# A change to a kernel

A Trainium2 kernel in Tile for eight cores. Each change is traced through the code before it is run; then its result is given, and at the end why.

## The inputs

From the reference program:

~~~python
kernel_name = 'mk_prb_d1_jaxref_r8_2254c7'
~~~

The reference program's inputs, by name, type and shape, before any split over the cores:

~~~text
L0_attn_x: bfloat16 [2, 1024, 512]
L0_attn_wq_a: bfloat16 [192, 512]
L0_attn_q_norm_w: bfloat16 [192]
L0_attn_wq_b: bfloat16 [6144, 192]
L0_attn_wkv_a: bfloat16 [128, 512]
L0_attn_kv_norm_w: bfloat16 [64]
L0_attn_wkv_b: bfloat16 [8192, 64]
L0_attn_wo: bfloat16 [512, 4096]
L0_ffn_w12: bfloat16 [1024, 512]
L0_ffn_b12: bfloat16 [1024]
L0_ffn_w3: bfloat16 [512, 512]
L0_ffn_b3: bfloat16 [512]
~~~

## The kernel

This version passes the check below.

~~~python
from collections import deque
import numpy as np
import ml_dtypes
import concourse.bass as bass
from concourse import mybir
BF = mybir.dt.bfloat16
F16 = mybir.dt.float16
F32 = mybir.dt.float32
AF = mybir.ActivationFunctionType
ALU = mybir.AluOpType
ET = mybir.EngineType
G8 = [list(range(8))]
C8 = ("core_a", "core_b", "hbm")
def input_shard_spec():
    return {
        "L0_attn_x": ("core_a", None, None),
        "L0_attn_wq_b": (C8, None),
        "L0_attn_wkv_b": (C8, None),
        "L0_attn_wo": (None, C8),
        "L0_ffn_w12": (C8, None),
        "L0_ffn_w3": (C8, None),
    }
def _tables():
    bf = ml_dtypes.bfloat16
    ident = np.eye(128, dtype=np.float32)
    perm = np.zeros((128, 128), np.float32)
    for hh in range(2):
        for i in range(32):
            for two in range(2):
                perm[hh * 64 + 2 * i + two, hh * 64 + two * 32 + i] = 1
    swap = np.zeros((128, 128), np.float32)
    swap[np.arange(128) ^ 32, np.arange(128)] = 1
    const = np.concatenate([ident, perm, swap], axis=1).astype(bf)
    freqs = (1.0 / 10000.0 ** (np.arange(0, 64, 2, dtype=np.float32) / np.float32(64))).astype(np.float32)
    tabk = np.zeros((4, 128, 128), np.float32)
    tabq = np.zeros((4, 128, 512), np.float32)
    mask = np.zeros((4, 128, 128), np.float32)
    p = np.arange(128)
    for j in range(4):
        tok = 4 * np.arange(256) + j
        ang = (tok[None, :].astype(np.float32) * freqs[p % 32][:, None]).astype(np.float32)
        sign = np.where((p % 64) < 32, -1.0, 1.0)[:, None]
        tabq[j, :, 0:256] = np.cos(ang)
        tabq[j, :, 256:512] = np.sin(ang) * sign
        for i in range(2):
            t = (512 * i + 4 * p + j)[:, None].astype(np.float32)
            a = (t * freqs[None, :]).astype(np.float32)
            tabk[j, :, 32 * i:32 * i + 32] = np.cos(a)
            tabk[j, :, 64 + 32 * i:96 + 32 * i] = np.sin(a)
        key = 4 * (p % 32) + p // 32
        ok = (key[:, None] <= (4 * np.arange(32) + j)[None, :]).astype(np.float32)
        mask[j] = np.tile(ok, (1, 4))
    col = np.arange(1024)
    tok = 128 * (col // 128) + 4 * (col % 32) + (col % 128) // 32
    thr = np.zeros((4, 128, 32), np.float32)
    for j in range(4):
        thr[j] = 128 * (np.arange(32) % 8)[None, :] + (4 * (p % 32) + j)[:, None]
    return const, tabk, tabq.astype(np.float16), mask.astype(bf), tok.astype(np.float32)[None, :], thr
def kernel(tc, ins, outs):
    nc = tc.nc
    out = outs[0]
    x = ins["L0_attn_x"]
    const_np, tabk_np, tabq_np, mask_np, tok_np, thr_np = _tables()
    const_d = nc.inline_tensor(const_np, name="const_tab")
    tabk_d = nc.inline_tensor(tabk_np, name="ropek_tab")
    tabq_d = nc.inline_tensor(tabq_np, name="ropeq_tab")
    tok_d = nc.inline_tensor(tok_np, name="tok_tab")
    thr_d = nc.inline_tensor(thr_np, name="thr_tab")
    mask_d = nc.inline_tensor(mask_np, name="mask_tab")
    with (
        tc.sbuf_pool(name="sb", bufs=1) as sb,
        tc.sbuf_pool(name="wk", bufs=2) as wk,
        tc.sbuf_pool(name="pt", bufs=6) as pt,
        tc.psum_pool(name="ps", bufs=1) as ps,
    ):
        def S_tile(shape, dt, name):
            return ps.tile(shape, dt, tag="S", bufs=3, name=name)
        def M_tile(shape, dt, name):
            return ps.tile(shape, dt, tag="M", bufs=2, name=name)
        W1all = sb.tile([128, 2, 8, 512], BF, name="W1all")
        kall = sb.tile([128, 8, 256], BF, name="kall")
        fall = sb.tile([128, 8, 768], BF, name="fall")
        oall = sb.tile([128, 2, 8, 512], BF, name="oall")
        og = sb.tile([128, 8 * 1026], BF, name="og")
        ogr = sb.tile([128, 8, 1024], BF, name="redo_og")
        def row(ap):
            return ap.rearrange("j p f -> p (j f)")
        cst = sb.tile([128, 384], BF, name="cst")
        wqn = sb.tile([128, 4, 192], BF, name="wqn")
        wkvb = sb.tile([128, 8, 64], BF, name="wkvb")
        wqp = sb.tile([64, 4, 192], BF, name="wqp")
        wkva = sb.tile([128, 512], BF, name="wkva")
        wqa = sb.tile([96, 2, 512], BF, name="wqa")
        w12 = sb.tile([128, 512], BF, name="w12")
        w3 = sb.tile([64, 512], BF, name="w3")
        xq = sb.tile([128, 2, 512], BF, name="xq")
        tabk = sb.tile([128, 128], F32, name="tabk")
        tabq = sb.tile([128, 512], F16, name="tabq")
        mask = sb.tile([128, 128], BF, name="mask")
        wo = sb.tile([128, 4, 512], BF, name="wo")
        kvw = sb.tile([128, 64], BF, name="kvw")
        b3 = sb.tile([128, 512], BF, name="b3")
        qnw_b = sb.tile([96, 2], BF, name="qnw_b")
        b12_b = sb.tile([128, 8], BF, name="b12_b")
        wqb = ins["L0_attn_wq_b"].rearrange("(h d) k -> d h k", h=4)
        man = tc.manual_schedule(engines={ET.PE, ET.Activation, ET.DVE, ET.Pool, ET.SP})
        col = tc.collective(replica_groups=G8, shared_outs=[W1all[:], kall[:], fall[:], oall[:], og[:], ogr[:]], sems=10, stream="w")
        ident, perm_p, perm_s = cst[:, 0:128], cst[:, 128:256], cst[:, 256:384]
        epsq = sb.tile([128, 2], F32, name="epsq")
        wd = sb.tile([128, 512], BF, name="wd")
        Cv = sb.tile([128, 8, 65], BF, name="Cv")
        def rstd_of(dst, var, eps, mul, n):
            t = wk.tile([128, n], F32, tag="rs_t", name="rs_t")
            nc.scalar.activation(out=t[:], in_=var, func=AF.Ln, scale=mul, bias=epsq[:, eps:eps + 1])
            nc.scalar.activation(out=dst, in_=t[:], func=AF.Exp, scale=-0.5)
        with man, col as cc:
            j_sp = nc.sync.partition_id() % 4
            b_dve = nc.vector.partition_id() // 4
            nc.gpsimd.memset(wd[:], 0.0)
            nc.gpsimd.memset(epsq[:, 0:1], 1e-5)
            nc.gpsimd.memset(epsq[:, 1:2], 1e-6)
            nc.gpsimd.memset(Cv[:, :, 64:65], 1.0)
            xs = x[0].rearrange("(i p j) h -> p i j h", p=128, j=4)
            nc.scalar.dma_start(out=cst[:], in_=const_d[:, :])
            nc.scalar.dma_start(out=wkva[:], in_=ins["L0_attn_wkv_a"][:, :])
            nc.scalar.dma_start(out=wqn[:], in_=wqb[0:128])
            nc.sync.dma_start(out=xq[:], in_=xs[:, :, bass.ds(j_sp, 1), :].rearrange("p i j h -> p i (j h)"))
            nc.scalar.dma_start(out=wkvb[:], in_=ins["L0_attn_wkv_b"].rearrange("(h d) c -> d h c", d=128))
            nc.scalar.preload_act_table_set("natural_log_exp_and_others")
            nc.sync.dma_start(out=wqa[:], in_=ins["L0_attn_wq_a"].rearrange("(k p) h -> p k h", p=96))
            nc.sync.dma_start(out=wqp[:], in_=wqb[128:192])
            nc.sync.dma_start(out=tabk[:], in_=row(tabk_d[bass.ds(j_sp, 1), :, :]))
            nc.sync.dma_start(out=kvw[:], in_=ins["L0_attn_kv_norm_w"].rearrange("(o c) -> o c", o=1).to_broadcast([128, 64]))
            nc.sync.dma_start(out=qnw_b[:], in_=ins["L0_attn_q_norm_w"].rearrange("(k p) -> p k", p=96))
            nc.sync.dma_start(out=tabq[:], in_=row(tabq_d[bass.ds(j_sp, 1), :, :]))
            nc.sync.dma_start(out=mask[:], in_=row(mask_d[bass.ds(j_sp, 1), :, :]))
            nc.sync.dma_start(out=w12[:], in_=ins["L0_ffn_w12"][:, :])
            nc.sync.dma_start(out=w3[:], in_=ins["L0_ffn_w3"][:, :])
            def late_loads():
                nc.vector.tensor_copy(out=wo[0:1, 0, 0:1], in_=kpay[0:1, 0:1])
                nc.sync.dma_start(out=wo[:], in_=ins["L0_attn_wo"].rearrange("(n p) d -> p n d", p=128))
                nc.sync.dma_start(out=b12_b[:], in_=ins["L0_ffn_b12"].rearrange("(r p) -> p r", p=128))
                nc.sync.dma_start(out=b3[:], in_=ins["L0_ffn_b3"].rearrange("(o c) -> o c", o=1).to_broadcast([128, 512]))
            s_w1, s_k, s_f, s_o, s_g = cc.sems[0:2], cc.sems[2], cc.sems[3], cc.sems[4:6], cc.sems[6:10]
            def send(dst, src, sem):
                inc = cc.remote_dma_broadcast_einops(dst, src, remote_sem=sem, repeat="R p f -> S p R f")
                cc.wait_inc(sem, inc, acquire=[dst])
            def bank(tag, shape, dt, name):
                return ps.tile(shape, dt, tag=tag, bufs=1, name=name)
            wps = bank("pv1", [128, 512], F32, "wps")
            def spin(n, w=512):
                for _ in range(n):
                    nc.tensor.matmul(wps[:, 0:w], wd[:, 0:128], wd[:, 0:w], start=True, stop=True)
            spin(6)
            wkvaT = sb.tile([128, 4, 128], BF, name="wkvaT")
            pst = S_tile([128, 4, 128], BF, "wkvaT_ps")
            for kc in range(4):
                nc.tensor.transpose(pst[:, kc, :], wkva[:, 128 * kc:128 * kc + 128], ident)
            nc.scalar.copy(out=wkvaT[:], in_=pst[:])
            st = sb.tile([128, 2, 6], F32, name="st")
            mv = sb.tile([128, 2, 2], F32, name="mv")
            for i in range(2):
                nc.vector.bn_stats(out=st[:, i, :], in_=xq[:, i, :])
                nc.vector.bn_aggr(out=mv[:, i, :], in_=st[:, i, :])
            rs = sb.tile([128, 2], F32, name="rs")
            rstd_of(rs[:], mv[:, :, 1], 0, 1.0, 2)
            xn = sb.tile([128, 2, 512], BF, name="xn")
            for i in range(2):
                nc.vector.tensor_scalar(out=xn[:, i, :], in0=xq[:, i, :], scalar1=mv[:, i, 0:1], scalar2=rs[:, i:i + 1],
                                        op0=ALU.subtract, op1=ALU.mult)
            W1 = sb.tile([96, 2, 2, 2, 128], BF, name="W1")
            spin(3)
            wqaT = sb.tile([128, 4, 192], BF, name="wqaT")
            pst = bank("acc", [128, 4, 192], BF, "wqaT_ps")
            qcps = S_tile([96, 2, 2, 2, 64], F32, "qc_ps")
            for p in range(2):
                for kh in range(2):
                    for hh in range(2):
                        h = 2 * p + hh
                        nc.tensor.matmul(qcps[:, p, kh, 1 - hh, :], wqn[:, h, 96 * kh:96 * kh + 96], wkvb[:, 2 * h, :],
                                         start=True, stop=True)
            spin(2, 256)
            for kc in range(4):
                for kh in range(2):
                    nc.tensor.transpose(pst[:, kc, 96 * kh:96 * kh + 96], wqa[:, kh, 128 * kc:128 * kc + 128], ident[0:96, 0:96])
            nc.scalar.copy(out=wqaT[:], in_=pst[:])
            peps = S_tile([96, 2, 2, 2, 64], BF, "pe_ps")
            for h in range(4):
                for kh in range(2):
                    nc.tensor.transpose(peps[:, h // 2, kh, h % 2, :], wqp[:, h, 96 * kh:96 * kh + 96], perm_p[0:64, 0:64])
            def w1_send(p):
                send(W1all[0:96, p], W1[:, p].rearrange("a t k c -> a (t k c)"), s_w1[p])
            xT = sb.tile([128, 4, 256], BF, name="xT")
            for i in range(2):
                px = M_tile([128, 4, 128], BF, "xT_ps")
                for kc in range(4):
                    nc.tensor.transpose(px[:, kc, :], xn[:, i, 128 * kc:128 * kc + 128], ident)
                if i == 0:
                    nc.scalar.copy(out=xT[:, :, 0:128], in_=px[:])
                else:
                    nc.vector.tensor_copy(out=xT[:, :, 128:256], in_=px[:])
            nc.scalar.copy(out=W1[:, :, 0].rearrange("a p k c -> a p (k c)"), in_=qcps[:].rearrange("a p k h c -> a p (k h c)"))
            nc.vector.tensor_copy(out=W1[:, 0, 1], in_=peps[:, 0].rearrange("a k h c -> a k (h c)"))
            w1_send(0)
            kvps = bank("pv0", [128, 2, 128], F32, "kv_ps")
            spin(2)
            for i in range(2):
                for kc in range(4):
                    nc.tensor.matmul(kvps[:, i, :], xT[:, kc, 128 * i:128 * i + 128], wkvaT[:, kc, :], start=kc == 0, stop=kc == 3)
            qaps = S_tile([128, 2, 192], F32, "qa_ps")
            for i in range(2):
                for kc in range(4):
                    nc.tensor.matmul(qaps[:, i, :], xT[:, kc, 128 * i:128 * i + 128], wqaT[:, kc, :], start=kc == 0, stop=kc == 3)
            spin(3)
            ssq = sb.tile([128, 2], F32, name="kssq")
            junk = sb.tile([128, 192], F32, name="junk")
            for i in range(2):
                nc.scalar.activation(out=junk[:, 0:64], in_=kvps[:, i, 0:64], func=AF.Square, accum_out=ssq[:, i:i + 1])
            kcat = sb.tile([128, 2, 128], BF, name="kcat")
            kpay = sb.tile([128, 256], BF, name="kpay")
            pe = kvps[:, :, 64:128].rearrange("p i (f two) -> p two i f", two=2)
            ck = tabk[:, 0:64].rearrange("p (i f) -> p i f", i=2)
            sk = tabk[:, 64:128].rearrange("p (i f) -> p i f", i=2)
            rt = sb.tile([128, 4, 2, 32], F32, name="rt")
            nc.vector.tensor_tensor(out=rt[:, 0], in0=pe[:, 0], in1=ck, op=ALU.mult)
            nc.vector.tensor_tensor(out=rt[:, 1], in0=pe[:, 1], in1=sk, op=ALU.mult)
            krs = sb.tile([128, 2], F32, name="krs")
            rstd_of(krs[:], ssq[:], 1, 1.0 / 64, 2)
            qssq = sb.tile([128, 2], F32, name="qssq")
            for i in range(2):
                nc.scalar.activation(out=junk[:], in_=qaps[:, i, :], func=AF.Square, accum_out=qssq[:, i:i + 1])
            qrs = sb.tile([128, 2], F32, name="qrs")
            rstd_of(qrs[:], qssq[:], 1, 1.0 / 192, 2)
            nc.vector.tensor_tensor(out=rt[:, 2], in0=pe[:, 0], in1=sk, op=ALU.mult)
            nc.vector.tensor_tensor(out=rt[:, 3], in0=pe[:, 1], in1=ck, op=ALU.mult)
            nc.vector.tensor_tensor(out=kcat[:, :, 0:32], in0=rt[:, 0], in1=rt[:, 1], op=ALU.subtract)
            nc.vector.tensor_tensor(out=kcat[:, :, 32:64], in0=rt[:, 2], in1=rt[:, 3], op=ALU.add)
            kTps = S_tile([128, 256], BF, "kT_ps")
            for i in range(2):
                nc.vector.scalar_tensor_tensor(out=kcat[:, i, 64:128], in0=kvps[:, i, 0:64], scalar=krs[:, i:i + 1], in1=kvw[:],
                                               op0=ALU.mult, op1=ALU.mult)
            for i in range(2):
                nc.tensor.transpose(kTps[:, 128 * i:128 * i + 128], kcat[:, i, :], ident)
            nc.scalar.preload_act_table_set("exp_and_others")
            nc.vector.tensor_copy(out=kpay[:], in_=kTps[:])
            send(kall[:], kpay[:], s_k)
            qan = sb.tile([128, 2, 192], BF, name="qan")
            for i in range(2):
                nc.vector.tensor_scalar(out=qan[:, i, :], in0=qaps[:, i, :], scalar1=qrs[:, i:i + 1], scalar2=None, op0=ALU.mult)
            qnw = sb.tile([96, 2], F32, name="qnw")
            nc.vector.tensor_copy(out=qnw[:], in_=qnw_b[:])
            qaT = sb.tile([96, 2, 256], BF, name="qaT")
            qTps = [S_tile([96, 256], BF, f"qT_ps{kh}") for kh in range(2)]
            for kh in range(2):
                for i in range(2):
                    nc.tensor.transpose(qTps[kh][:, 128 * i:128 * i + 128], qan[:, i, 96 * kh:96 * kh + 96], ident)
            fpay = sb.tile([128, 768], BF, name="fpay")
            pst = bank("acc", [128, 768], BF, "f_ps")
            for kc in range(4):
                nc.tensor.transpose(pst[:, 128 * kc:128 * kc + 128], w12[:, 128 * kc:128 * kc + 128], ident)
            for mc in range(4):
                nc.tensor.transpose(pst[:, 512 + 64 * mc:576 + 64 * mc], w3[:, 128 * mc:128 * mc + 128], ident[0:64, 0:64])
            nc.vector.tensor_scalar(out=qaT[:, 0, :], in0=qTps[0][:], scalar1=qnw[:, 0:1], scalar2=None, op0=ALU.mult)
            nc.scalar.activation(out=qaT[:, 1, :], in_=qTps[1][:], func=AF.Copy, scale=qnw[:, 1:2])
            nc.vector.tensor_copy(out=W1[:, 1, 1], in_=peps[:, 1].rearrange("a k h c -> a k (h c)"))
            w1_send(1)
            late_loads()
            nc.scalar.copy(out=fpay[:], in_=pst[:])
            send(fall[:], fpay[:], s_f)
            QA_all = sb.tile([128, 4, 8, 4, 32], BF, name="QA_all")
            QB_all = sb.tile([128, 4, 8, 4, 32], BF, name="QB_all")
            QAs = [QA_all[:, sp] for sp in range(4)]
            QBs = [QB_all[:, sp] for sp in range(4)]
            cosq = tabq[:, 0:256].unsqueeze(1).to_broadcast([128, 2, 256])
            sinq = tabq[:, 256:512].unsqueeze(1).to_broadcast([128, 2, 256])
            raws, sws = [], []
            def qp_mm(sp, half, ty, alloc):
                p, u = sp // 2, sp % 2
                pq = alloc([128, 2, 256], F32, f"q{ty}_ps")
                for rr in range(2):
                    r = 4 * u + 2 * half + rr
                    for kh in range(2):
                        nc.tensor.matmul(pq[:, rr, :], W1all[0:96, p, r, ty * 256 + kh * 128:ty * 256 + kh * 128 + 128],
                                         qaT[:, kh, :], start=kh == 0, stop=kh == 1)
                return pq
            def qv(t, lo, half):
                return t[lo:lo + 64, :, 2 * half:2 * half + 2, :].rearrange("p g h m -> p h g m")
            def sv(t, lo):
                return t[lo:lo + 64].rearrange("p h (g m) -> p h g m", m=32)
            def qc_evict(sp, half, pqc):
                nc.scalar.copy(out=qv(QBs[sp], 0, half), in_=sv(pqc, 0))
                if sp == 0:
                    nc.scalar.copy(out=qv(QAs[sp], 64, half), in_=sv(pqc, 64))
                else:
                    nc.vector.tensor_copy(out=qv(QAs[sp], 64, half), in_=sv(pqc, 64))
            def rope_cos(raw, eng):
                t1 = wk.tile([128, 2, 256], BF, tag="t1", bufs=6, name="t1")
                eng.tensor_tensor(out=t1[:], in0=raw[:], in1=cosq, op=ALU.mult)
                return t1
            def rope(sp, half, t1, swp):
                t2 = wk.tile([128, 2, 256], BF, tag="t2", name="t2")
                nc.vector.tensor_tensor(out=t2[:], in0=swp, in1=sinq, op=ALU.mult)
                nc.vector.tensor_tensor(out=qv(QAs[sp], 0, half), in0=sv(t1, 0), in1=sv(t2, 0), op=ALU.add)
                nc.gpsimd.tensor_tensor(out=qv(QBs[sp], 64, half), in0=sv(t1, 64), in1=sv(t2, 64), op=ALU.add)
            def qproj_pe(sp, half, pq=None):
                if pq is None:
                    pq = qp_mm(sp, half, 1, E_tile)
                raw = wk.tile([128, 2, 256], BF, tag="raw", bufs=6, name="raw")
                swp = wk.tile([128, 2, 256], BF, tag="swp", bufs=6, name="swp")
                if half:
                    nc.vector.tensor_copy(out=raw[:], in_=pq[:])
                else:
                    nc.scalar.copy(out=raw[:], in_=pq[:])
                for a in range(4):
                    b = a ^ 1
                    nc.sync.dma_start(out=swp[32 * a:32 * a + 32], in_=raw[32 * b:32 * b + 32])
                t1 = rope_cos(raw, nc.gpsimd)
                unfinished.add((sp, half))
                def finish():
                    unfinished.discard((sp, half))
                    rope(sp, half, t1, swp[:])
                push(0, finish, at=now[0] + 7)
            def qproj_c(sp, half, pq=None):
                qc_evict(sp, half, pq or qp_mm(sp, half, 0, E_tile))
            fillers = deque()
            now = [0]
            unfinished = set()
            def push(cost, fn, *args, at=0, ready=lambda: True):
                fillers.append((at, cost, lambda: fn(*args), ready))
            def next_filler(step, credit):
                for f in fillers:
                    if f[0] <= step and (f[1] == 0 or credit > 0) and f[3]():
                        fillers.remove(f)
                        return f
                return None
            n_early = [0]
            def E_tile(shape, dt, name):
                n_early[0] += 1
                if n_early[0] % 3 == 0 and now[0] < 24:
                    return bank("acc", shape, dt, name)
                return M_tile(shape, dt, name)
            def send_o(p):
                send(oall[:, p], opay[:, p, :], s_o[p])
            KA = sb.tile([128, 8, 4, 32], BF, name="KA")
            KB = sb.tile([128, 8, 4, 32], BF, name="KB")
            def k_select(K, flip):
                for lo, hi in (((0, 128),) if not flip else ((0, 64), (64, 128))):
                    src = (lo + 64 * flip) % 128
                    nc.vector.tensor_copy(out=K[lo:hi].rearrange("p k j m -> p j k m"),
                                          in_=kall[src:src + hi - lo, bass.ds(b_dve * 4, 4), :].rearrange("p j (k m) -> p j k m", m=32))
            pqs = {}
            def swapped(half):
                sws.append(bank(("pv0", "acc")[half], [128, 512], F32, "sw_ps"))
                nc.tensor.matmul(sws[half][:], perm_s, raws[half][:].rearrange("p r f -> p (r f)"), start=True, stop=True)
            for half in range(2):
                pqs[half] = qp_mm(0, half, 1, M_tile)
            for half in range(2):
                raws.append(wk.tile([128, 2, 256], BF, tag="raw", bufs=6, name="raw"))
                nc.scalar.copy(out=raws[half][:], in_=pqs[half][:])
            swapped(0)
            pqs[2] = qp_mm(0, 0, 0, S_tile)
            swapped(1)
            pqs[3] = qp_mm(0, 1, 0, S_tile)
            k_select(KA, 0)
            for half in range(2):
                qc_evict(0, half, pqs[2 + half])
            t1s = [rope_cos(raws[half], nc.vector) for half in range(2)]
            for half in range(2):
                rope(0, half, t1s[half], sws[half][:].rearrange("p (r f) -> p r f", r=2))
            k_select(KB, 1)
            pq1 = [qp_mm(1, half, 1, M_tile) for half in range(2)]
            pq1.append(qp_mm(1, 0, 0, lambda sh, dt, nm: bank("pv1", sh, dt, nm)))
            KAf = KA[:].rearrange("p k j m -> p k (j m)")
            KBf = KB[:].rearrange("p k j m -> p k (j m)")
            def values():
                cps = bank("acc", [128, 8, 64], BF, "c_ps")
                for k in range(8):
                    nc.tensor.transpose(cps[:, k, :], KBf[0:64, k, :], ident[0:64, 0:64])
                nc.vector.tensor_copy(out=Cv[:, :, 0:64], in_=cps[:])
            woT = sb.tile([128, 4, 512], BF, name="woT")
            opay = sb.tile([128, 2, 512], BF, name="opay")
            def wo_trans(hp):
                pst = E_tile([128, 2, 512], BF, "wo_ps")
                for hh in range(2):
                    h = 2 * hp + hh
                    for nb in range(4):
                        nc.tensor.transpose(pst[:, hh, 128 * nb:128 * nb + 128], wo[:, nb, 128 * h:128 * h + 128], ident)
                nc.vector.tensor_copy(out=woT[:, 2 * hp:2 * hp + 2, :], in_=pst[:])
            def wo_absorb(p):
                pso = E_tile([128, 512], F32, "ov_ps")
                for hh in range(2):
                    h = 2 * p + hh
                    nc.tensor.matmul(pso[64 * hh:64 * hh + 64, :], wkvb[:, 2 * h + 1, :], woT[:, h, :], start=True, stop=True)
                nc.vector.tensor_copy(out=opay[:, p, :], in_=pso[:])
                send_o(p)
            b12 = sb.tile([128, 8], F32, name="b12")
            b12h = sb.tile([128, 8], F32, name="b12h")
            xb = sb.tile([128, 2, 512], F32, name="xb")
            x4 = sb.tile([128, 4, 256], BF, name="x4")
            osb = sb.tile([128, 1026], BF, name="osb")
            rall = sb.tile([128, 2, 8, 4], F32, name="rall")
            scale = 1.0 / float(np.sqrt(np.float32(192.0)))
            def small_prep():
                nc.gpsimd.tensor_copy(out=b12[:], in_=b12_b[:])
                nc.gpsimd.tensor_scalar(out=b12h[:], in0=b12_b[:], scalar1=0.5, scalar2=None, op0=ALU.mult)
                for i in range(2):
                    nc.gpsimd.tensor_tensor(out=xb[:, i, :], in0=xq[:, i, :], in1=b3[:], op=ALU.add)
            def ffn1(m):
                pf = M_tile([128, 2, 256], F32, "f12_ps")
                for t in range(2):
                    for kc in range(4):
                        nc.tensor.matmul(pf[:, t, :], fall[:, 4 * t + m, 128 * kc:128 * kc + 128], xT[:, kc, :],
                                         start=kc == 0, stop=kc == 3)
                th = wk.tile([128, 256], F32, tag="th", name="th")
                a = wk.tile([128, 256], F32, tag="fa", name="fa")
                v = wk.tile([128, 256], F32, tag="fv", name="fv")
                nc.scalar.activation(out=th[:], in_=pf[:, 0, :], func=AF.Tanh, scale=0.5, bias=b12h[:, m:m + 1])
                nc.vector.tensor_scalar(out=a[:], in0=pf[:, 0, :], scalar1=b12[:, m:m + 1], scalar2=0.5, op0=ALU.add, op1=ALU.mult)
                nc.vector.scalar_tensor_tensor(out=v[:], in0=pf[:, 1, :], scalar=b12[:, 4 + m:5 + m], in1=a[:], op0=ALU.add, op1=ALU.mult)
                nc.gpsimd.tensor_tensor(out=th[:], in0=th[:], in1=v[:], op=ALU.mult)
                nc.gpsimd.tensor_tensor(out=x4[:, m, :], in0=th[:], in1=v[:], op=ALU.add)
            accs = {}
            def halves(tb):
                return [(0, 512)] if tb == 1 else [(0, 256), (256, 512)]
            def ffn2(tb):
                accs[tb] = [ps.tile([128, hi - lo], F32, tag=("acc", "M")[n], bufs=n + 1, name=f"acc{tb}{n}")
                            for n, (lo, hi) in enumerate(halves(tb))]
                for mc in range(4):
                    for n, (lo, hi) in enumerate(halves(tb)):
                        nc.tensor.matmul(accs[tb][n][:], x4[:, mc, 128 * tb:128 * tb + 128],
                                         fall[:, lo // 64:hi // 64, 512 + 64 * mc:576 + 64 * mc],
                                         start=mc == 0, stop=False, skip_group_check=True)
            OTs, done, shipped = {}, {0: [], 1: []}, []
            def otrans(tb, sp, On):
                tp = M_tile([128, 4, 128], BF, "oT_ps")
                for g in range(4):
                    nc.tensor.transpose(tp[:, g, :], On[:, g, :], ident)
                OT = wk.tile([128, 4, 4, 32], BF, tag="OT", bufs=5, name="OT")
                nc.vector.tensor_copy(out=OT[:], in_=tp[:].rearrange("p g (h m) -> p h g m", h=4))
                OTs[tb, sp] = OT
                push(1050, oproj, tb, sp, at=now[0] + 2, ready=lambda: tb in accs)
            def oproj(tb, sp):
                p, u = sp // 2, sp % 2
                OT = OTs[tb, sp]
                for n, (lo, hi) in enumerate(halves(tb)):
                    for h in range(4):
                        nc.tensor.matmul(accs[tb][n][:], OT[:, h].rearrange("p g m -> p (g m)"), oall[:, p, 4 * u + h, lo:hi],
                                         start=False, stop=len(done[tb]) == 3 and h == 3, skip_group_check=True)
                done[tb].append(sp)
                if len(done[tb]) == 4:
                    push(0, ship, tb)
            ov = out.rearrange("b (i p j) h -> i p b j h", p=128, j=4)
            def ship(tb):
                for n, (lo, hi) in enumerate(halves(tb)):
                    w = hi - lo
                    base = 512 * (1 - tb) + lo
                    pw = w + 2 * n
                    part = osb[:, base:base + pw]
                    got = og[:, 8 * base:8 * (base + pw)].rearrange("p (r f) -> p r f", r=8)
                    nc.vector.tensor_tensor(out=part[:, 0:w], in0=accs[tb][n][:], in1=xb[:, tb, lo:hi], op=ALU.add)
                    send(got, part, s_g[2 * (1 - tb) + n - (1 - tb)])
                    for b in range(2):
                        eng = nc.scalar if b and tb == 0 else nc.sync
                        eng.dma_start(out=ov[tb][:, b, :, lo:hi], in_=got[:, 4 * b:4 * b + 4, 0:w])
                shipped.append(tb)
            def check_rows():
                ok = wk.tile([128, 64], F32, tag="ok", name="ok")
                rflat = rall[:].rearrange("p a b c -> p (a b c)")
                nc.vector.tensor_scalar(out=ok[:], in0=rflat, scalar1=1e-30, scalar2=None, op0=ALU.is_ge)
                nc.vector.scalar_tensor_tensor(out=ok[:], in0=rflat, scalar=1e25, in1=ok[:], op0=ALU.is_le, op1=ALU.mult)
                nc.vector.tensor_reduce(out=osb[:, 1024:1025], in_=ok[:], axis=mybir.AxisListType.X, op=ALU.min)
                nc.vector.memset(osb[:, 1025:1026], 0.0)
            def redo_flag():
                got = og[:, 8 * 768:8 * 1026].rearrange("p (r f) -> p r f", r=8)
                lo = sb.tile([128, 2], BF, name="lo")
                nc.vector.tensor_reduce(out=lo[:, 0:1], in_=got[:, :, 256], axis=mybir.AxisListType.X, op=ALU.min)
                fp = S_tile([1, 1], F32, "flag_ps")
                nc.tensor.matmul(fp[:], lo[:, 0:1], Cv[:, 0, 64:65], start=True, stop=True)
                flag = sb.tile([1, 1], mybir.dt.int32, name="flag")
                nc.vector.tensor_scalar(out=flag[:], in0=fp[:], scalar1=127.5, scalar2=None, op0=ALU.is_lt)
                return nc.values_load(flag[0:1, 0:1], min_val=0, max_val=1)
            def redo_with_row_max():
                tok = sb.tile([128, 1024], F32, name="tok")
                thr = sb.tile([128, 32], F32, name="thr")
                nc.sync.dma_start(out=tok[:], in_=tok_d[:, :].to_broadcast([128, 1024]))
                nc.sync.dma_start(out=thr[:], in_=row(thr_d[bass.ds(j_sp, 1), :, :]))
                OT_all = W1all[:, 0].rearrange("p r (a f) -> p (r a) f", f=128)
                Pm = W1all[:, 1, 0:2, :].rearrange("p r f -> p (r f)")
                PT = W1all[:, 1, 2:4, :].rearrange("p r (a f) -> p (r a) f", f=128)
                qt = [sb.tile([128, 128], BF, name=f"redo_q{s}") for s in range(2)]
                sm = sb.tile([128, 1024], F32, name="redo_s")
                Onr = sb.tile([128, 128], BF, name="redo_on")
                col = sb.tile([128, 4], F32, name="redo_col")
                with tc.For_i(0, 32, 1) as it:
                    for s in range(2):
                        Qf = (QA_all, QB_all)[s][:].rearrange("p a g h m -> p (a g) (h m)")
                        nc.vector.tensor_copy(out=qt[s][:], in_=Qf[:, bass.ds(it, 1), :].rearrange("p o f -> p (o f)"))
                        nc.vector.tensor_scalar(out=sm[:], in0=tok[:], scalar1=thr[:, bass.ds(it, 1)], scalar2=-3e38,
                                                op0=ALU.is_gt, op1=ALU.mult)
                        for hf in range(2):
                            sp_ = S_tile([128, 512], F32, "rs_ps")
                            nc.tensor.matmul(sp_[:], qt[s][:], (KAf, KBf)[s][:, 4 * hf:4 * hf + 4, :], start=True, stop=True)
                            part = sm[:, 512 * hf:512 * hf + 512]
                            nc.vector.tensor_tensor(out=part, in0=sp_[:], in1=part, op=ALU.add)
                        nc.vector.tensor_reduce(out=col[:, 0:1], in_=sm[:], axis=mybir.AxisListType.X, op=ALU.max)
                        nc.vector.tensor_scalar(out=col[:, 1:2], in0=col[:, 0:1], scalar1=-scale, scalar2=None, op0=ALU.mult)
                        nc.scalar.activation(out=Pm, in_=sm[:], func=AF.Exp, scale=scale, bias=col[:, 1:2],
                                             accum_out=col[:, 2:3])
                        tp = M_tile([128, 8, 128], BF, "rt_ps")
                        for k in range(8):
                            nc.tensor.transpose(tp[:, k, :], Pm[:, 128 * k:128 * k + 128], ident)
                        nc.vector.tensor_copy(out=PT, in_=tp[:])
                        po = bank("pv0", [128, 64], F32, "ro_ps")
                        for k in range(8):
                            nc.tensor.matmul(po[:], PT[:, k, :], Cv[:, k, 0:64], start=k == 0, stop=k == 7)
                        nc.vector.reciprocal(out=col[:, 3:4], in_=col[:, 2:3])
                        nc.vector.tensor_scalar(out=Onr[:, 64 * s:64 * s + 64], in0=po[:], scalar1=col[:, 3:4], scalar2=None,
                                                op0=ALU.mult)
                    to = bank("pv1", [128, 128], BF, "rot_ps")
                    nc.tensor.transpose(to[:], Onr[:], ident)
                    nc.vector.tensor_copy(out=OT_all[:, bass.ds(it, 1), :].rearrange("p o f -> p (o f)"), in_=to[:])
                osr = sb.tile([128, 1024], BF, name="redo_os")
                OTv = OT_all.rearrange("p (a g) (h m) -> p a g h m", a=4, h=4)
                for tb in range(2):
                    acc = bank("acc", [128, 512], F32, "ra_ps")
                    for mc in range(4):
                        nc.tensor.matmul(acc[:], x4[:, mc, 128 * tb:128 * tb + 128], fall[:, :, 512 + 64 * mc:576 + 64 * mc],
                                         start=mc == 0, stop=False)
                    for sp in range(4):
                        for h in range(4):
                            OTc = wk.tile([128, 4, 32], BF, tag="OTc", name="OTc")
                            nc.vector.tensor_copy(out=OTc[:], in_=OTv[:, sp, 4 * tb:4 * tb + 4, h, :])
                            nc.tensor.matmul(acc[:], OTc[:].rearrange("p g m -> p (g m)"), oall[:, sp // 2, 4 * (sp % 2) + h, :],
                                             start=False, stop=sp == 3 and h == 3)
                    nc.vector.tensor_tensor(out=osr[:, 512 * tb:512 * tb + 512], in0=acc[:], in1=xb[:, tb, :], op=ALU.add)
                send(ogr[:], osr[:], s_g[3])
                for tb in range(2):
                    for b in range(2):
                        nc.sync.dma_start(out=ov[tb][:, b], in_=ogr[:, 4 * b:4 * b + 4, 512 * tb:512 * tb + 512])
            def chunk_list(tb):
                o = 4 * tb
                diag = [[(s, o + g, o + g) for g in range(4)] for s in (0, 1)]
                row = [[[(s, k, o + g) for g in range(4)] for k in range(o)] for s in (0, 1)]
                misc = [[(s, o, o + 1), (s, o, o + 2), (s, o, o + 3), (s, o + 2, o + 3)] for s in (0, 1)]
                mix = [(s, o + 1, o + g) for s in (0, 1) for g in (2, 3)]
                if not tb:
                    return [diag[0], misc[0], mix, diag[1], misc[1]], [1, 2, 0, 3, 4]
                ch = [diag[0], row[0][0], row[0][1], diag[1], row[1][0], row[1][1], mix, row[0][2], row[1][2],
                      misc[0], row[0][3], misc[1], row[1][3]]
                return ch, [1, 2, 4, 5, 6, 7, 8, 9, 10, 0, 11, 12, 3]
            steps, pvseq = [], []
            for tb in (1, 0):
                for sp in range(4):
                    ch, order = chunk_list(tb)
                    first = len(steps)
                    steps += [(tb, sp, c, ch[c]) for c in range(len(ch))]
                    pvseq += [first + c for c in order]
            Ptiles, pvt, Ons, masks = {}, {}, {}, deque()
            def emit_S(n):
                tb, sp, c, ch = steps[n]
                Q = (QAs[sp], QBs[sp])
                sps = S_tile([128, 512], F32, "s_ps")
                i = 0
                while i < 4:
                    e = i
                    while e < 3 and ch[e + 1][:2] == ch[i][:2] and ch[e + 1][2] == ch[e][2] + 1:
                        e += 1
                    s, k, g0 = ch[i]
                    w = e - i + 1
                    nc.tensor.matmul(sps[:, 128 * i:128 * (i + w)], (KAf, KBf)[s][:, k, :],
                                     Q[s][:, g0:g0 + w].rearrange("p g h m -> p (g h m)"), start=True, stop=True)
                    i = e + 1
                P = pt.tile([128, 4, 128], BF, tag="Pd" if c in (0, 3) else "P", bufs=5 if c in (0, 3) else 6, name="P")
                nc.scalar.activation(out=P[:].rearrange("p u f -> p (u f)"), in_=sps[:], func=AF.Exp, scale=scale)
                if c in (0, 3):
                    masks.append((n + 2, P))
                Ptiles[n] = P
            def emit_PV(n):
                tb, sp, c, ch = steps[n]
                if (tb, sp) not in pvt:
                    pvt[tb, sp] = [ps.tile([128, 512], F32, tag=f"pv{s}", bufs=1, name=f"pv{s}") for s in range(2)]
                    pvt[tb, sp].append([0, 0])
                total = sum(1 for t in steps if t[0] == tb and t[1] == sp for (s, k, g) in t[3] if s == 0)
                P = Ptiles.pop(n)
                for i, (s, k, g) in enumerate(ch):
                    cnt = pvt[tb, sp][2]
                    gg = g % 4
                    nc.tensor.matmul(pvt[tb, sp][s][:, gg * 65:gg * 65 + 65], P[:, i, :], Cv[:, k, :],
                                     start=cnt[s] == 0, stop=cnt[s] == total - 1, skip_group_check=True)
                    cnt[s] += 1
                    if cnt[s] == total:
                        if (tb, sp) not in Ons:
                            Ons[tb, sp] = wk.tile([128, 4, 128], BF, tag="On", name="On")
                        On = Ons[tb, sp]
                        pvv = pvt[tb, sp][s][:, 0:260].rearrange("p (g c) -> p g c", c=65)
                        rv = rall[:, tb, 2 * sp + s, :]
                        nc.vector.reciprocal(out=rv, in_=pvv[:, :, 64])
                        if tb == 0 and sp == 3 and s == 0:
                            for g in range(4):
                                nc.scalar.activation(out=On[:, g, 0:64], in_=pvv[:, g, 0:64], func=AF.Copy, scale=rv[:, g:g + 1])
                        else:
                            nc.vector.tensor_tensor(out=On[:, :, 64 * s:64 * s + 64], in0=pvv[:, :, 0:64],
                                                    in1=rv.unsqueeze(2).to_broadcast([128, 4, 64]), op=ALU.mult)
                        if cnt[1 - s] == total:
                            if tb == 0 and sp == 3:
                                check_rows()
                            after_set(tb, sp, On)
            def after_set(tb, sp, On):
                push(300, otrans, tb, sp, On, at=now[0] + 2)
                if tb == 1 and sp == 1:
                    push(1050, ffn2, 1, at=now[0] + 7)
                if tb == 1 and sp == 3:
                    push(1050, ffn2, 0, ready=lambda: 1 in shipped)
            push(0, values, at=2)
            for half in range(2):
                qproj_pe(1, half, pq1[half])
            qproj_c(1, 0, pq1[2])
            for sp in (1, 2, 3):
                for half in range(2):
                    if sp > 1:
                        push(530, qproj_pe, sp, half)
                    if sp > 1 or half:
                        push(530, qproj_c, sp, half)
                if sp == 1:
                    push(530, wo_trans, 0, at=14)
                    push(530, wo_trans, 1, at=16)
                    push(530, wo_absorb, 0, at=19)
                    push(530, wo_absorb, 1, at=21)
                    push(0, small_prep)
            for m in range(4):
                push(1050, ffn1, m, at=14)
            credit = -1200
            n_steps = len(steps)
            for i in range(n_steps + 4):
                now[0] = i
                if i < n_steps:
                    assert not any(q[0] == steps[i][1] for q in unfinished)
                    emit_S(i)
                if i >= 4:
                    emit_PV(pvseq[i - 4])
                if masks and masks[0][0] <= i:
                    P = masks.popleft()[1]
                    nc.vector.tensor_tensor(out=P[:], in0=P[:], in1=mask[:].unsqueeze(1).to_broadcast([128, 4, 128]), op=ALU.mult)
                credit = min(credit + 400, 900)
                while i <= n_steps:
                    f = next_filler(i, credit)
                    if f is None:
                        break
                    credit -= f[1]
                    f[2]()
            while fillers:
                next_filler(1 << 20, 1)[2]()
            redo = redo_flag()
            with tc.If(redo):
                redo_with_row_max()
~~~

## The check

Each version is built for the chip and then run in the instruction-level simulator with its race detector on. The run must end, and the outputs must be finite and agree with the reference within bounds. A version can fail by a data race, a semaphore race, a deadlock, NaN or inf, wrong values, a read of memory that it has not written, or a refusal by the build. The simulator fills memory that was never written with NaN and refuses most reads of bytes that still belong to an earlier tile. Tile gives a tile its slot at its first write; tiles of one tag take their slots in the order in which the code first writes them, while other ready work may be reordered; a deadlock over slots is found when the kernel is built.

## Change 1, to the kernel above

~~~diff
--- before.py
+++ after.py
@@ -295,7 +295,7 @@
                     nc.vector.tensor_copy(out=qv(QAs[sp], 64, half), in_=sv(pqc, 64))
             def rope_cos(raw, eng):
                 t1 = wk.tile([128, 2, 256], BF, tag="t1", bufs=6, name="t1")
-                eng.tensor_tensor(out=t1[:], in0=raw[:], in1=cosq, op=ALU.mult)
+                eng.tensor_tensor(out=t1[:], in0=raw, in1=cosq, op=ALU.mult)
                 return t1
             def rope(sp, half, t1, swp):
                 t2 = wk.tile([128, 2, 256], BF, tag="t2", name="t2")
@@ -305,21 +305,29 @@
             def qproj_pe(sp, half, pq=None):
                 if pq is None:
                     pq = qp_mm(sp, half, 1, E_tile)
-                raw = wk.tile([128, 2, 256], BF, tag="raw", bufs=6, name="raw")
-                swp = wk.tile([128, 2, 256], BF, tag="swp", bufs=6, name="swp")
+                if half == 0:
+                    raw2[sp] = wk.tile([128, 2, 2, 256], BF, tag="raw2", bufs=2, name="raw2")
+                raw = raw2[sp][:, half]
                 if half:
-                    nc.vector.tensor_copy(out=raw[:], in_=pq[:])
+                    nc.vector.tensor_copy(out=raw, in_=pq[:])
                 else:
-                    nc.scalar.copy(out=raw[:], in_=pq[:])
+                    nc.scalar.copy(out=raw, in_=pq[:])
+                t1 = rope_cos(raw, nc.gpsimd)
+                t1s2[sp, half] = t1
+                if half == 0:
+                    unfinished.add(sp)
+                    return
+                swp = wk.tile([128, 2, 2, 256], BF, tag="swp2", bufs=2, name="swp2")
                 for a in range(4):
                     b = a ^ 1
-                    nc.sync.dma_start(out=swp[32 * a:32 * a + 32], in_=raw[32 * b:32 * b + 32])
-                t1 = rope_cos(raw, nc.gpsimd)
-                unfinished.add((sp, half))
-                def finish():
-                    unfinished.discard((sp, half))
-                    rope(sp, half, t1, swp[:])
-                push(0, finish, at=now[0] + 7)
+                    nc.sync.dma_start(out=swp[32 * a:32 * a + 32], in_=raw2[sp][32 * b:32 * b + 32])
+                def finish(h):
+                    if h:
+                        unfinished.discard(sp)
+                    rope(sp, h, t1s2[sp, h], swp[:, h])
+                push(0, finish, 0, at=now[0] + 6)
+                push(0, finish, 1, at=now[0] + 7)
+            raw2, t1s2 = {}, {}
             def qproj_c(sp, half, pq=None):
                 qc_evict(sp, half, pq or qp_mm(sp, half, 0, E_tile))
             fillers = deque()
@@ -355,7 +363,7 @@
             for half in range(2):
                 pqs[half] = qp_mm(0, half, 1, M_tile)
             for half in range(2):
-                raws.append(wk.tile([128, 2, 256], BF, tag="raw", bufs=6, name="raw"))
+                raws.append(wk.tile([128, 2, 256], BF, tag="raw", bufs=2, name="raw"))
                 nc.scalar.copy(out=raws[half][:], in_=pqs[half][:])
             swapped(0)
             pqs[2] = qp_mm(0, 0, 0, S_tile)
@@ -364,7 +372,7 @@
             k_select(KA, 0)
             for half in range(2):
                 qc_evict(0, half, pqs[2 + half])
-            t1s = [rope_cos(raws[half], nc.vector) for half in range(2)]
+            t1s = [rope_cos(raws[half][:], nc.vector) for half in range(2)]
             for half in range(2):
                 rope(0, half, t1s[half], sws[half][:].rearrange("p (r f) -> p r f", r=2))
             k_select(KB, 1)
@@ -606,7 +614,7 @@
                                 check_rows()
                             after_set(tb, sp, On)
             def after_set(tb, sp, On):
-                push(300, otrans, tb, sp, On, at=now[0] + 2)
+                push(300, otrans, tb, sp, On, at=now[0] + 3)
                 if tb == 1 and sp == 1:
                     push(1050, ffn2, 1, at=now[0] + 7)
                 if tb == 1 and sp == 3:
@@ -634,7 +642,7 @@
             for i in range(n_steps + 4):
                 now[0] = i
                 if i < n_steps:
-                    assert not any(q[0] == steps[i][1] for q in unfinished)
+                    assert steps[i][1] not in unfinished
                     emit_S(i)
                 if i >= 4:
                     emit_PV(pvseq[i - 4])
~~~

### Trace

1. Hunks, in order.
- `rope_cos` uses `in0=raw` instead of `raw[:]`; callers must hand over a view.
- `qproj_pe`: the per-half `raw`/`swp` (6 slots each) become `raw2` [128,2,2,256] and `swp2` of the same shape, 2 slots each. Half 0 returns early; half 1 issues four DMAs and pushes `finish` 0 and 1 at +6 and +7. `unfinished` now holds `sp`.
- `raws` takes tag `raw` with bufs=2.
- `t1s` passes `raws[half][:]`.
- `otrans` is pushed at +3, not +2 (tags On, M, OT).
- The assert tests `steps[i][1] not in unfinished`.

2. Names and views. `raw = raw2[sp][:, half]` is a [128,2,256] view, matching `cosq` and the `t1` tile. `raws[half][:]` is the other caller's view. No call still passes a bare tile. `raw2, t1s2 = {}, {}` follows the def, but the first `qproj_pe(1, half, pq1[half])` runs near the end of the kernel, so the dictionaries exist. `push(0, finish, 0, at=...)` binds 0 through `*args`; `finish` captures this call's `sp` and `swp`. Nothing is unbound.

3. Operands and space. GpSimd reads `raw` and `tabq`, both SBUF. DVE and ACT still evacuate `pq`; GpSimd never touches PSUM. `swp[:, h]` is [128,2,256] against `sinq`. Each DMA moves [32,2,2,256] to the same shape, stepping partitions only in dim 0, as the Trainium skill requires (SBUF). Old bytes per partition: 6×1024 + 6×1024 = 12288. New: 2×1024 + 2×2048 + 2×2048 = 10240. Space shrinks.

4. Does every byte of `raw2` have a writer before the DMA? Half 0 is written by `nc.scalar.copy(out=raw, ...)`, half 1 by `nc.vector.tensor_copy`. The four DMAs are traced after both, in the half-1 call, and read a tile whose two writers Tile tracks. The blocks with `b = a ^ 1` for a=0..3 cover partitions 32-63, 0-31, 96-127 and 64-95, so `swp2` is fully written. `rope` reads `swp` after those DMAs through tracked dependencies. No unwritten byte is read.

5. When do the filler calls run? Credit starts at -1200 and gains 400 a step. Step 3: 400, runs c(1,1), leaves -130. Step 4: 270, pe(2,0), -260. Step 5: 140, c(2,0), -390. Step 6: 10, pe(2,1), -520. Step 8: 280, c(2,1), -250. Step 9: 150, pe(3,0), -380. Step 10: 20, c(3,0), -510. Step 12: 290, pe(3,1), -240. Step 13: 160, c(3,1), -370. Finishes cost 0, so they run at sp1: 6, 7; sp2: 12, 13; sp3: 18, 19.

6. Can the assert fire, or Q be read before it is written? With tb=1 the sets begin at steps 0, 13, 26 and 39. `unfinished` loses 1 at step 7, 2 at 13 and 3 at 19, each before 13, 26 and 39. `finish(0)` precedes `finish(1)` by both time and list order, so discarding only at h=1 is sound. The assert holds at build.

7. Do two slots suffice? `raw2` for sp3 is first written at step 9 and reuses sp1's slot; its readers (two `rope_cos`, four DMAs) were traced before the loop and need nothing later. `swp2` for sp3 is first written at step 12; sp1's readers were traced at 6 and 7. sp2's `swp2` keeps the other slot until step 13. For `t1`, six slots: the seventh and eighth tiles (steps 9 and 12) take sp0's slots, released by `rope(0, ...)` before the loop. For tag `raw`, only the two sp0 tiles remain. The slot question ends without a wait pointing forward in program order.

8. Engine-order cycle inside the new block? For sp1, GpSimd's `t1` for half 0 needs the ACT copy; half 1's needs the DVE copy; the SP DMAs need both. The finish's DVE multiply needs the DMAs, and its GpSimd add needs DVE's `t2`. Every arrow points backwards in the traced order, including `t2` slot reuse. No cycle.

9. Does the later `otrans` starve tag `On` (bufs=2)? Credit continued: 14 wo_trans0 (-500); 16 wo_trans1 (-230); 17 ffn1 (-880); 20 and 21 absorbs (-340); 22, 25, 28 ffn1 (-690 at the last); 30 otrans(1,0), -190; 32 otrans(1,1), 310; 36 `ffn2(1)` from 900, -150; 37 oproj(1,0), -800; 40 oproj(1,1), -650. Set (1,2) ends at 42: otrans 45, oproj 47. Set (1,3) ends at 55: otrans 58, oproj at 60 and ship(1). 61: `ffn2(0)`, -800. 64: otrans(0,0), 100. 66: oproj(0,0), -150. 68: otrans(0,1), 350. 70: oproj(0,1), -150.

10. First writes of `On`, which happen when s=0 completes: (1,2) at 39, after slot owner (1,0) at 30; (1,3) at 52, after (1,1) at 32; (0,0) at 58, after (1,2) at 45; (0,1) at 63, after (1,3) at 58; (0,2) at 68, after (0,0) at 64; (0,3) at 73, after (0,1) at 68. Each predecessor's transposes are already traced. otrans(0,2), due at 73, misses the `i <= n_steps` limit of 72 and moves to the final drain, where (0,2) and (0,3) hold exactly two slots.

11. The drain. It runs otrans(0,2), otrans(0,3), oproj(0,2), oproj(0,3), then ship(0). `accs[0]` exists since 61, so `ready` holds; `done[0]` reaches 3 before the last oproj, so the stop flag lands correctly. `accs[0]` keeps one M slot; the other serves each `tp`, evacuated by its own tensor_copy. OT has five slots; the sixth tile, (0,1) at 68, takes (1,0)'s, consumed at 37.

12. PSUM and E_tile. Costs and times of the `E_tile` calls are unchanged, so the every-third `acc` choice is too. `ffn2(1)` at 36 takes `acc` after the early users.

13. Weighing: no certain or possible fault stands. The riskiest new access is the merged DMA read of `raw2[sp]` across halves written by two engines, closed by its issue only after both copies; next is `On` reuse at 68, closed by otrans(0,0) at 64. The forecast is a pass.

Verdict before the run: it passes the check (chance of passing: 92 in 100).

### Result

The version passed the check.

## Why change 1 passed

A near version read memory that it had not written, or went out of bounds:

~~~text
concourse.bass_interp.WorkerFailure: Worker process crashed during simulation: 1 (exit code 1), 2 (exit code 1), 3 (exit code 1), 4 (exit code 1), 5 (exit code 1), 6 (exit code 1), 7 (exit code 1), 8 (exit code 1)
Worker 1 raised ValueError: raw_403: access pattern [[32768, 2], [1, 16384]] at element offset 16384, with 2-byte elements, spans bytes [0, 32768) of each partition, counted from the tensor's first byte there, but the tensor's bytes there are [0, 1024). On trn2 a run past the end does not wrap into the next partition: it lands on whatever is allocated after the tensor in the same one. Keep the access inside the tensor, or allocate one tensor that covers the whole range
[cut]
~~~

From that version to this one (the hunks that bear on the fault; 5 others are left out):

~~~diff
--- before.py
+++ after.py
@@ -306,20 +306,27 @@
                 if pq is None:
                     pq = qp_mm(sp, half, 1, E_tile)
-                raw = wk.tile([128, 2, 256], BF, tag="raw", bufs=6, name="raw")
-                swp = wk.tile([128, 2, 256], BF, tag="swp", bufs=6, name="swp")
+                if half == 0:
+                    raw2[sp] = wk.tile([128, 2, 2, 256], BF, tag="raw2", bufs=2, name="raw2")
+                raw = raw2[sp][:, half]
                 if half:
-                    nc.vector.tensor_copy(out=raw[:], in_=pq[:])
+                    nc.vector.tensor_copy(out=raw, in_=pq[:])
                 else:
-                    nc.scalar.copy(out=raw[:], in_=pq[:])
-                rv = raw[:].rearrange("(a two q) r f -> two a q (r f)", two=2, q=32)
-                wv = swp[:].rearrange("(a two q) r f -> two a q (r f)", two=2, q=32)
-                for two in range(2):
-                    nc.sync.dma_start(out=wv[two], in_=rv[1 - two])
+                    nc.scalar.copy(out=raw, in_=pq[:])
                 t1 = rope_cos(raw, nc.gpsimd)
-                unfinished.add((sp, half))
-                def finish():
-                    unfinished.discard((sp, half))
-                    rope(sp, half, t1, swp[:])
-                push(0, finish, at=now[0] + 7)
+                t1s2[sp, half] = t1
+                if half == 0:
+                    unfinished.add(sp)
+                    return
+                swp = wk.tile([128, 2, 2, 256], BF, tag="swp2", bufs=2, name="swp2")
+                for a in range(4):
+                    b = a ^ 1
+                    nc.sync.dma_start(out=swp[32 * a:32 * a + 32], in_=raw2[sp][32 * b:32 * b + 32])
+                def finish(h):
+                    if h:
+                        unfinished.discard(sp)
+                    rope(sp, h, t1s2[sp, h], swp[:, h])
+                push(0, finish, 0, at=now[0] + 6)
+                push(0, finish, 1, at=now[0] + 7)
+            raw2, t1s2 = {}, {}
             def qproj_c(sp, half, pq=None):
                 qc_evict(sp, half, pq or qp_mm(sp, half, 0, E_tile))
~~~

The place most easily broken is the half-swap DMA between 32-partition blocks. It holds because `nc.sync.dma_start(out=swp[32 * a:32 * a + 32], in_=raw2[sp][32 * b:32 * b + 32])` takes its partitions from a slice of dim 0, 32 consecutive rows, with later dims inside the row. The two copies that fill `raw2[sp]` are traced before it.

The near version viewed a [128, 2, 256] tile as `"(a two q) r f -> two a q (r f)"` and moved `rv[1 - two]` to `wv[two]`. A row is 512 elements, so the step in `a` is 64 × 512 = 32768, count 2, and `q` with `(r f)` is 32 × 512 = 16384 elements. The offset for `rv[1]` is 32 × 512 = 16384. The message prints exactly this on `raw_403`, `[[32768, 2], [1, 16384]]` at offset 16384, so the read with `two` = 0 is the access. Its run of 32768 bytes meets 1024 bytes per partition.

The deciding rule, in the Trainium skill (DMA), is that partitions come from dim 0 alone and a run past the row's end does not wrap; the message states the second half. The parent kernel's slice loop already kept to it.

The trace in hindsight. The forecast was right. Step 3 decided it, with "stepping partitions only in dim 0"; step 4 checked that the four blocks cover all 128 partitions. The recount agrees on the space (12288 to 10240 bytes), the credit walk, the finishes at 6 and 7, 12 and 13, 18 and 19, and the first writes of `On` at 39, 52, 58, 63, 68 and 73. Step 13 ranks the write-before-read order of the merged DMA highest, while the near version failed on the access shape that step 3 closed. The pass settles the slot and assert doubts of steps 6 to 11 for the build and simulator; a chip run is not run.

To carry over. When a change regroups partition-swapping DMAs on SBUF, write out each side's [step, count] pairs and check that partitions are stepped by dim 0 alone, with every later run inside the tensor's row.
